# Batched token normalisation, modulation and two-layer network in split float32r precision

A Trainium2 kernel in raw Bass, and a series of changes to it. Each change is traced through the code, then its result is given.

The kernel runs 16 batches of 512 tokens through five instruction queues: a first chunk, `chunk(1)`, a hardware loop and a last chunk. PE makes modulation factors in `made_ps`, accumulates the first layer in `hid_ps` and the second in `o_ps`. ACT copies operands into float32r high parts, DVE subtracts to get low parts and does the normalisation arithmetic, Pool gathers rows and computes inverse deviations, and SP loads and stores. Counting semaphores carry every cross-engine order, most of them compared with a value that grows with the batch number. Each queue also holds its own calls in line: the Trainium skill ("TensorE: Matmul & The Clock Gate") states that the ScalarE and VectorE queues are strict FIFO and that matmuls start and end in program order.

## The inputs

The reference program's inputs, by name, type and shape:

~~~text
x: float32 [16, 512, 512]
itok_BxS_0_999: int32 [16, 512]
itok_BxS_0_4: int32 [16, 512]
cond_512: float32 [16, 256]
cond_64: float32 [16, 64]
fside_Bx32_0: float32 [16, 32]
mask_BxS_ik0: int32 [16, 512]
L0_cond_pw_g: float32 [500, 512]
L0_cond_pw_b: float32 [500, 512]
L0_cond_cp_g: float32 [5, 512]
L0_cond_cp_b: float32 [5, 512]
L0_cond_tm_g: float32 [5, 512]
L0_cond_tm_b: float32 [5, 512]
L0_cond_ms_g: float32 [3, 512]
L0_cond_ms_b: float32 [3, 512]
L0_cond_mem_W1: float32 [256, 512]
L0_cond_mem_b1: float32 [512]
L0_cond_mem_W2: float32 [512, 512]
L0_cond_mem_b2: float32 [512]
L0_cond_mem_g: float32 [512]
L0_cond_mem_be: float32 [512]
L0_cond_noi_W1: float32 [64, 512]
L0_cond_noi_b1: float32 [512]
L0_cond_noi_W2: float32 [512, 512]
L0_cond_noi_b2: float32 [512]
L0_cond_noi_g: float32 [512]
L0_cond_noi_be: float32 [512]
L0_cond_res_W1: float32 [32, 512]
L0_cond_res_b1: float32 [512]
L0_cond_res_W2: float32 [512, 512]
L0_cond_res_b2: float32 [512]
L0_cond_res_g: float32 [512]
L0_cond_res_be: float32 [512]
L0_cond_int_W1: float32 [3072, 512]
L0_cond_int_b1: float32 [512]
L0_cond_int_W2: float32 [512, 512]
L0_cond_int_b2: float32 [512]
L0_cond_int_g: float32 [512]
L0_cond_int_be: float32 [512]
L0_cond_aw: float32 [6]
~~~

## The kernel

This version passes the check below. Parts that the changes do not touch are left out, as marked.

~~~python
from contextlib import ExitStack
import numpy as np
import concourse.bass as bass
from concourse import mybir
from concourse.alu_op_type import AluOpType as ALU
BATCHES, TOKENS, D = 16, 512, 512
P = 128
TT = TOKENS // P
FT = D // P
KT = 4 * FT
PAIRS = KT // 2
SLOTS = 4
STAGE = 6
EPS = 1e-5
NETS = 3
NR = NETS * 32
ORDER = [("x", f) for f in range(FT)]
for _f in range(FT):
    ORDER += [("t", _f), ("s", _f)]
ORDER += [("h", f) for f in range(FT)]
MODS = KT - FT
TS0, H0 = 2, 6
WARM = (18, 4)
HI, LO, AGAIN, SCL = 0, 32, 64, 16
def build(nc, x, xT, ids, pid, small, small_at, tm_g, ms_g, rows, net_vecs, pw, cp, W1s, W2s, int_W1, int_W2, out):
    f32, f32r, i32 = mybir.dt.float32, mybir.dt.float32r, mybir.dt.int32
    ACT = mybir.ActivationFunctionType
    AX = mybir.AxisListType
    x_v = x.rearrange("b (p t) d -> b p t d", t=TT)
    out_v = out.rearrange("b (p t) d -> b p t d", t=TT)
    stats_dram = nc.dram_tensor("token_stats", (2, P, 2 * TT), f32, kind="Internal").ap()
    with ExitStack() as ctx:
        def sb(name, shape, dt=f32):
            return ctx.enter_context(nc.sbuf_tensor(name, shape, dt))
        def sem(name):
            return ctx.enter_context(nc.semaphore(name))
# ... lines 37 to 43 left out
        with ExitStack() as before:
            v_ring = before.enter_context(nc.sbuf_tensor("v_ring", [P, SLOTS, 2, TOKENS], f32))
        cat_lo = sb("cat_lo", [P, SLOTS, 2, TOKENS], f32r)
        with ExitStack() as prologue:
            def scratch(name, shape, dt=f32):
                return prologue.enter_context(nc.sbuf_tensor(name, shape, dt))
# ... lines 50 to 55 left out
        with ExitStack() as before:
            z_sb = before.enter_context(nc.sbuf_tensor("z_sb", [P, FT, TOKENS], f32))
        hid_lo = sb("hid_lo", [P, FT, TOKENS], f32r)
        w1_hi = sb("w1_hi", [P, KT, D], f32r)
        with ExitStack() as before:
            w1_raw = before.enter_context(nc.sbuf_tensor("w1_raw", [P, KT, D], f32))
        w1_lo = sb("w1_lo", [P, KT, D], f32r)
        with ExitStack() as before:
            keep = before.enter_context(nc.sbuf_tensor("keep", [P, NETS * FT, D], f32))
# ... lines 65 to 69 left out
        with ExitStack() as before:
            net_b2 = before.enter_context(nc.sbuf_tensor("net_b2", [NR, D], f32))
# ... lines 72 to 103 left out
        def part(name, *dims):
            at, n = small_at[name]
            v = small_sb[:, at:at + n]
            return v.rearrange("p (a b) -> p a b", b=dims[0]) if dims else v
        w_mix, ident, cls_val = part("aw"), part("identity"), part("class_of")
        b1_cols, ib1_cols = part("b1T"), part("ib1T")
# ... lines 110 to 113 left out
        hid_ps = ctx.enter_context(nc.psum_tensor("hid_ps", [P, FT, D], f32))
        made_ps = ctx.enter_context(nc.psum_tensor("made_ps", [P, 2, TOKENS], f32))
        o_ps = ctx.enter_context(nc.psum_tensor("o_ps", [P, 2, D], f32))
# ... lines 117 to 151 left out
        net_silu = sem("net_silu")
        net_stats = sem("net_stats")
        net_ve = sem("net_ve")
        net_rs = sem("net_rs")
# ... lines 156 to 225 left out
        def wait(eng, s, value):
            if not isinstance(value, int) or value > 0:
                eng.wait_ge(s, value)
        tiles = []
# ... lines 230 to 232 left out
        SOURCE = {"h": 0, "t": 1, "s": 5}
        NET = [add(W1s[0], c * P) for c in range(2)] + [add(W1s[n], 0, W1s[n].shape[0]) for n in (1, 2)]
        NETW2 = [add(W2s[n], k * P) for k in range(FT) for n in range(NETS)]
        W2 = [add(int_W2, k * P) for k in range(FT)]
        PE_TILES = NET + NETW2
        MOD = [-1 - i for i in range(MODS)]
        ACT_TILES = MOD + W2
        DVE_TILES = MOD + W2
# ... lines 241 to 255 left out
        def _(sp):
# ... lines 257 to 269 left out
            def keep_load(k):
                for j in range(NETS):
                    row = (2 + j) * D + k * P
                    sp.dma_start(keep[:, NETS * k + j, :], int_W1[row:row + P, :]
                                 ).then_inc((sum_in if j == 0 else sum_more_in)[k], 16)
            def spread_stats(b):
                sp.wait_ge(x_packed, 4 * b + 2)
# ... lines 277 to 328 left out
            for n in W2:
                stage_load(n)
            def chunk(b, first=False, last=False):
                if not (first or last):
                    load_x(b + 1)
                    load_ids(b + 1)
                    load_xT(b + 1)
                if not first:
                    store(b - 1, 0)
                if not last:
                    spread_stats(b + 1)
                if first:
                    sp.wait_ge(batch_rows, 1)
                    sp.dma_start(rows_bc[:, :, :], rows.partition_broadcast(P)).then_inc(rows_bc_in, 16)
                if not first:
                    for t in range(1, TT):
                        store(b - 1, t)
            chunk(0, first=True)
            chunk(1)
            with sp.Fori(0, BATCHES - 3) as i:
# ... lines 349 to 356 left out
        def _(pool):
            def rstd(stat_sem, stat_count, ve, ve_sem, rs, rs_sem, mv, cols, nth):
# ... lines 359 to 361 left out
                pool.tensor_tensor(rs[:, cols], ve[:, cols], minus_half[:, cols], ALU.pow).then_inc(rs_sem, 1)
            def x_rstd(b):
                if isinstance(b, int) and b == 1:
                    pool.wait_ge(dev_diag, 1)
                    pool.wait_ge(rest_diag, 1)
                else:
                    wait(pool, stats_out, 16 * (b - 1))
                rstd(xaggr, TT * (b + 1), xve, xve_done, xrs, xrs_done, xmv, slice(0, TT), b + 1)
                pool.nop(nofuse=True)
                if not (isinstance(b, int) and b == 0):
                    pool.tensor_copy(x_pack[:, 0, 0, :], xmv[:, :, 0]).then_inc(x_packed, 1)
                    pool.tensor_copy(x_pack[:, 1, 0, :], xmv[:, :, 0]).then_inc(x_packed, 1)
                pool.wait_ge(xrs_done, b + 1)
                pool.tensor_tensor(split[:, 0, :], xrs[:, :], split_by[:, :], ALU.mult).then_inc(xsplit, 1)
                pool.wait_ge(xsplit, 2 * b + 1)
                pool.tensor_tensor(split[:, 1, :], split[:, 0, :], xrs[:, :], ALU.subtract).then_inc(xsplit, 1)
                pool.wait_ge(xsplit, 2 * b + 2)
                pool.tensor_tensor(x_pack[:, 0, 1, :], split[:, 0, :], split[:, 1, :], ALU.subtract).then_inc(x_packed, 1)
                pool.wait_ge(x_packed, 4 * b + 1)
                pool.tensor_tensor(x_pack[:, 1, 1, :], xrs[:, :], x_pack[:, 0, 1, :], ALU.subtract).then_inc(x_packed, 1)
            def path_ids(b):
                for t in range(TT):
                    wait(pool, rows_in[t], 16 * b)
                pool.nop(nofuse=True)
                pool.tensor_copy(path_now[:, :], row_ids[:, bass.ds(b * 2 * TT, TT)]).then_inc(path_ready, 1)
                pool.wait_ge(path_ready, b + 1)
                pool.nop(nofuse=True)
# ... lines 389 to 395 left out
            def gather(b, t):
                wait(pool, yscaled, TT * (b - 1) + t + 1)
                pool.nop(nofuse=True)
                pool.indirect_dma_start(pw_rows[:, t, :], None, pw[:, :],
                                        bass.IndirectOffsetOnAxis(ap=path_now[:, t:t + 1], axis=0)
                                        ).then_inc(rows_in[t], 16)
# ... lines 402 to 407 left out
            def y_rstd(b, t):
                rstd(yaggr, TT * b + t + 1, yve, yve_done, yrs, yrs_done, ymv, slice(t, t + 1), TT * b + t + 1)
            def out_rstd(b, t):
                rstd(faggr, TT * b + t + 1, fve, fve_done, frs, frs_done, fmv, slice(t, t + 1), TT * b + t + 1)
            def add_x(b, t):
                pool.wait_ge(out_ready, TT * b + t + 1)
                pool.nop(nofuse=True)
                pool.dma_start(r_sb[:, t, :], x_v[b][:, t, :], accum_op=ALU.add).then_inc(added[t], 16)
            def net_rstd():
                pool.wait_ge(net_stats, 1)
                pool.tensor_tensor(nrs[0:NR, 0:1], nmv[0:NR, 1:2], eps_col[0:NR, 0:1], ALU.add).then_inc(net_ve, 1)
                pool.wait_ge(net_ve, 1)
                pool.tensor_tensor(nrs[0:NR, 1:2], nrs[0:NR, 0:1], minus_half[0:NR, 0:1], ALU.pow).then_inc(net_rs, 1)
# ... lines 421 to 425 left out
            pool.memset(split_by[:, :], 4097.0).then_inc(half_ready, 1)
            pool.memset(net_hidT[:, :, :], 0.0).then_inc(cols_cleared, 1)
            pool.memset(mT[:, :, :], 0.0).then_inc(cols_cleared, 1)
            pool.memset(cat_lo[:, 3, 0, 0:P // 2].bitcast(f32), 1.0).then_inc(sel_ready, 1)
            pool.memset(cat_lo[:, 3, 0, P // 2:P + P // 2].bitcast(f32), 0.0).then_inc(sel_ready, 1)
            pool.memset(cat_lo[:, 3, 0, P + P // 2:2 * P].bitcast(f32), 1.0).then_inc(sel_ready, 1)
            pool.wait_ge(cols_cleared, 3)
            pool.wait_ge(half_ready, 3)
            pool.wait_ge(sel_ready, 4)
            x_rstd(0)
            pool.wait_ge(row_ids_in, 16)
            path_ids(0)
            class_ids(0)
            for t in range(TT):
                gather(0, t)
            for t in range(TT):
                gather_class(0, t)
            for t in range(TT):
                y_rstd(0, t)
            def chunk(b, first=False, last=False):
                if first:
                    net_rstd()
                    x_rstd(b + 1)
                if not last:
                    path_ids(b + 1)
                    gather(b + 1, 0)
                    gather(b + 1, 1)
                if not first:
                    for t in (2, 3):
                        gather_class(b, t)
                    for t in (2, 3):
                        y_rstd(b, t)
                if not last:
                    gather(b + 1, 2)
                    gather(b + 1, 3)
                    class_ids(b + 1)
                if not first:
                    out_rstd(b - 1, 0)
                    add_x(b - 1, 0)
                    out_rstd(b - 1, 1)
                if not (first or last):
                    x_rstd(b + 1)
                if not first:
                    add_x(b - 1, 1)
                    out_rstd(b - 1, 2)
                    add_x(b - 1, 2)
                    out_rstd(b - 1, 3)
                if not last:
                    gather_class(b + 1, 0)
                    gather_class(b + 1, 1)
                if not first:
                    add_x(b - 1, 3)
                if not last:
                    y_rstd(b + 1, 0)
                    y_rstd(b + 1, 1)
            chunk(0, first=True)
            chunk(1)
            with pool.Fori(0, BATCHES - 3) as i:
# ... lines 484 to 499 left out
        def _(act):
# ... lines 501 to 506 left out
            def w_high(i):
                j = SOURCE[ORDER[i][0]]
                act.wait_ge(mod_in[i - FT], 16)
                act.activation(w1_hi[:, i, :], w1_raw[:, i, :], ACT.Copy, scale=w_mix[:, j:j + 1]).then_inc(act_used, 1)
# ... lines 511 to 515 left out
            def nets_rows():
                act.wait_ge(pe_used, count(PE_TILES, NET[-1]))
                act.activation(net_h[:, :], o_ps[0:NR, 0, :], ACT.Copy).then_inc(net_hid_rows, 1)
            def nets_silu():
                act.wait_ge(net_hid_turned, 1)
                act.wait_ge(cols_cleared, 2)
                for i in range(NETS * FT):
                    at = i % FT * NR + i // FT * 32
                    act.activation(net_hidT[:, i, 0:BATCHES], o_ps[:, 0, at:at + BATCHES],
                                   ACT.Silu, bias=b1_cols[:, i:i + 1]).then_inc(net_silu, 1)
            def mean_diagonal():
                act.wait_ge(xaggr, TT)
                for t in range(TT):
                    act.activation(mean_on[:, t * P:(t + 1) * P], ident, ACT.Copy,
                                   scale=xmv[:, t, 0:1]).then_inc(mean_diag, 1)
            def rest_diagonal():
                act.wait_ge(x_packed, 2)
                for t in range(TT):
                    ins = act.activation(dev_on[1][:, t * P:(t + 1) * P], ident, ACT.Copy, scale=x_pack[:, 1, 1, t:t + 1])
                ins.then_inc(rest_diag, 1)
            def class_high():
                act.wait_ge(class_summed, 1)
                act.wait_ge(net_stats, 1)
                act.activation(class_bias[:, :], o_ps[:, 1, :], ACT.Copy).then_inc(class_bias_hi, 1)
            def batch_copy():
                act.wait_ge(batch_summed, 1)
                act.activation(net_h[:, :], o_ps[0:NR, 1, :], ACT.Copy).then_inc(batch_rows, 1)
            def x_high(b, i):
                act.wait_ge(xT_half_in if isinstance(b, int) and b == 0 and i == 0 else xT_in, 16 * (b + 1))
                wait(act, used, 6 * (b - 1) + 5 + i)
                act.activation(cat_hi[:, slot(i), :, :], xc[:, 2 * i:2 * i + 2, :], ACT.Copy).then_inc(x_hi_done, 1)
            def ts_high(b, j):
                act.wait_ge(v_done, FT * b + j + 1)
                act.activation(cat_hi[:, slot(TS0 + j), :, :], v_ring[:, slot(TS0 + j), :, :], ACT.Copy).then_inc(ts_hi_done, 1)
            def h_high(b, i):
                act.wait_ge(filled, 6 * b + FT + i + 1)
                act.wait_ge(used, 6 * b + 3 + i)
                act.activation(cat_hi[:, slot(H0 + i), :, :], made_ps[:, :, :], ACT.Copy).then_inc(h_hi_done, 1)
            def y_hat(b, t):
                act.wait_ge(yscaled, TT * b + t + 1)
                act.wait_ge(yrs_done, TT * b + t + 1)
                act.activation(y_sb[:, t, :], y_sb[:, t, :], ACT.Copy, scale=yrs[:, t:t + 1]).then_inc(yhat_done, 1)
            def hidden(b, h):
# ... lines 559 to 562 left out
            def hidden_high(b, i):
                act.wait_ge(z_done, FT * b + 2 * i + 2)
                act.activation(hid_hi[:, 2 * i:2 * i + 2, :], z_sb[:, 2 * i:2 * i + 2, :], ACT.Copy).then_inc(hid_hi_done, 1)
# ... lines 566 to 574 left out
            act.wait_ge(table_in, 16 * 6)
            act.activation(class_tab[:, :, :], tab_raw, ACT.Copy).then_inc(tab_hi_done, 1)
            sum_high(0)
            sum_first(1)
            x_high(0, 1)
            sum_high(1)
            sum_first(2)
            mean_diagonal()
            sum_high(2)
            sum_first(3)
            rest_diagonal()
            sum_high(3)
            def first_chunk():
                w_high(4)
                w_high(5)
                ts_high(0, 0)
                nets_rows()
                w_high(6)
                w_high(7)
                ts_high(0, 1)
                nets_silu()
                w_high(8)
                w_high(9)
                w_high(10)
                w_high(11)
                ts_high(0, 2)
                w_high(12)
                w_high(13)
                w_high(14)
                w_high(15)
                ts_high(0, 3)
                for t in range(TT):
                    y_hat(0, t)
                h_high(0, 0)
                class_high()
                h_high(0, 1)
                x_high(1, 0)
                x_high(1, 1)
                batch_copy()
                for k in range(FT):
                    w2_high(k)
                act.wait_ge(batch_bias_ready, FT)
                for h in range(FT):
                    hidden(0, h)
            def chunk(b, last=False):
                hidden_high(b - 1, 0)
                ts_high(b, 0)
                hidden_high(b - 1, 1)
                y_hat(b, 0)
                y_hat(b, 1)
                ts_high(b, 1)
                ts_high(b, 2)
                y_hat(b, 2)
                y_hat(b, 3)
                ts_high(b, 3)
                h_high(b, 0)
                if not last:
                    x_high(b + 1, 0)
                h_high(b, 1)
                if not last:
                    x_high(b + 1, 1)
                    for h in range(FT):
                        hidden(b, h)
            def last_hidden(h):
                hidden(BATCHES - 1, h)
                act.wait_ge(z_done, FT * (BATCHES - 1) + h + 1)
                act.activation(hid_hi[:, h, :], z_sb[:, h, :], ACT.Copy).then_inc(last_hi_done, 1)
            first_chunk()
            chunk(1)
            with act.Fori(0, BATCHES - 3) as i:
                chunk(i + 2)
            chunk(BATCHES - 1, last=True)
            for h in range(FT):
                last_hidden(h)
        @block.vector
        def _(dve):
            def link(ins):
                links[0] += 1
                ins.then_inc(dve_chain, 1)
                dve.wait_ge(dve_chain, links[0])
            def x_stats(b, t):
                if t == 0:
                    dve.wait_ge(x_in, 16 * (b + 1))
                dve.bn_stats(xst[:, t, :], x_sb[:, t, :]).then_inc(xstat, 1)
                dve.wait_ge(xstat, TT * b + t + 1)
                dve.nop(nofuse=True)
                dve.bn_aggr(xmv[:, t, :], xst[:, t, :]).then_inc(xaggr, 1)
            def x_low(b, i):
                dve.wait_ge(x_hi_done, 2 * b + i + 1)
                dve.tensor_tensor(cat_lo[:, slot(i), :, :], xc[:, 2 * i:2 * i + 2, :],
                                  cat_hi[:, slot(i), :, :].bitcast(f32), ALU.subtract).then_inc(x_lo_done, 1)
            def stats_here(b):
                for v in range(2):
                    dve.wait_ge(stats_in[v], 16 * b)
            def centre(b):
                dve.wait_ge(x_lo_done, 2 * (b + 1))
                stats_here(b)
                mean = stats_bc[:, :, 0, :].rearrange("q p t -> q t p").unsqueeze(1).to_broadcast([P, FT, TT, P])
                v = xc[:, :, :].rearrange("q f (t p) -> q f t p", t=TT)
                dve.tensor_tensor(v, v, mean, ALU.subtract).then_inc(centred, FT)
            def centre_tile(f):
                dve.wait_ge(x_lo_done, f // 2 + 1)
                dve.wait_ge(mean_spread, 1)
                dve.tensor_tensor(xc[:, f, :], xc[:, f, :], mean_ps, ALU.subtract).then_inc(centred, 1)
            def onehot_first():
                dve.wait_ge(ids_in, 16)
                dve.tensor_scalar(onehot[:, :], ids_sb[:, :], cls_val[:, 0:1], None, ALU.is_equal).then_inc(onehot_ready, 1)
            def scaled_first():
                dve.wait_ge(ids_in, 16)
                dve.wait_ge(dev_spread, 1)
                dve.scalar_tensor_tensor(scaled[:, :], ids_sb[:, :], cls_val[:, 0:1], dev_ps,
                                         ALU.is_equal, ALU.mult).then_inc(scaled_ready, 1)
            def onehots(b):
                dve.wait_ge(ids_in, 16 * (b + 1))
                if isinstance(b, int) and b == 1:
                    dve.wait_ge(biased, FT - 1)
                    dve.wait_ge(hid_done, 1)
                else:
                    wait(dve, used, 6 * (b - 1) + 1)
                dve.tensor_scalar(onehot[:, :], ids_sb[:, :], cls_val[:, 0:1], None, ALU.is_equal).then_inc(onehot_ready, 1)
                stats_here(b)
                wait(dve, filled, 6 * (b - 1) + FT)
                dve.scalar_tensor_tensor(scaled[:, :].rearrange("q (t p) -> q t p", t=TT),
                                         ids_sb[:, :].rearrange("q (t p) -> q t p", t=TT), cls_val[:, 0:1],
                                         stats_bc[:, :, 1, :].rearrange("q p t -> q t p"),
                                         ALU.is_equal, ALU.mult).then_inc(scaled_ready, 1)
            def ts_mult(b, j):
                dve.wait_ge(filled, 6 * b + j + 1)
                if j == 0 or (isinstance(b, int) and b == 0):
                    dve.wait_ge(centred, FT * b + (j + 1 if isinstance(b, int) and b == 0 else FT))
                if j < 2:
                    wait(dve, hid_done, FT * b)
                else:
                    dve.wait_ge(used, 6 * b + j - 1)
                dve.tensor_tensor(v_ring[:, slot(TS0 + j), :, :], made_ps[:, :, :],
                                  xc[:, j:j + 1, :].to_broadcast([P, 2, TOKENS]), ALU.mult).then_inc(v_done, 1)
            def ts_low(b, j):
                dve.wait_ge(ts_hi_done, FT * b + j + 1)
                dve.tensor_tensor(cat_lo[:, slot(TS0 + j), :, :], v_ring[:, slot(TS0 + j), :, :],
                                  cat_hi[:, slot(TS0 + j), :, :].bitcast(f32), ALU.subtract).then_inc(ts_lo_done, 1)
            def h_low(b, i):
                dve.wait_ge(h_hi_done, 2 * b + i + 1)
                dve.tensor_tensor(cat_lo[:, slot(H0 + i), :, :], made_ps[:, :, :],
                                  cat_hi[:, slot(H0 + i), :, :].bitcast(f32), ALU.subtract).then_inc(h_lo_done, 1)
            def y_mul(b, t):
                dve.wait_ge(rows_in[t], 16 * (b + 1))
                dve.wait_ge(xrs_done, b + 1)
                wait(dve, filled, 6 * b)
                dve.scalar_tensor_tensor(y_sb[:, t, :], x_sb[:, t, :], xmv[:, t, 0:1], pw_rows[:, t, 0:D],
                                         ALU.subtract, ALU.mult).then_inc(ymul, 1)
            def y_add(b, t):
                n = TT * b + t + 1
                dve.wait_ge(ymul, n)
                dve.scalar_tensor_tensor(y_sb[:, t, :], y_sb[:, t, :], xrs[:, t:t + 1], pw_rows[:, t, D:2 * D],
                                         ALU.mult, ALU.add).then_inc(yadd, 1)
                dve.wait_ge(yadd, n)
                dve.bn_stats(yst[:, t, :], y_sb[:, t, :]).then_inc(ystat, 1)
                dve.wait_ge(ystat, n)
                dve.nop(nofuse=True)
                dve.bn_aggr(ymv[:, t, :], yst[:, t, :]).then_inc(yaggr, 1)
            def y_norm(b, t):
                n = TT * b + t + 1
                dve.wait_ge(yaggr, n)
                dve.wait_ge(class_rows_in[t], 16 * (b + 1))
                dve.scalar_tensor_tensor(y_sb[:, t, :], y_sb[:, t, :], ymv[:, t, 0:1], pw_rows[:, t, 0:D],
                                         ALU.subtract, ALU.mult).then_inc(yscaled, 1)
# ... lines 741 to 761 left out
            def offset_x(t):
                dve.wait_ge(ymul, TT * BATCHES)
                dve.tensor_tensor(x_sb[:, t, :], x_sb[:, t, :], be_bc, ALU.add).then_inc(x_offset, 1)
            def last_stats(t):
                n = TT * (BATCHES - 1) + t + 1
                dve.wait_ge(second_done, n)
                dve.bn_stats(fst[:, t, :], last_ps[t]).then_inc(fstat, 1)
                dve.wait_ge(fstat, n)
                dve.nop(nofuse=True)
                dve.bn_aggr(fmv[:, t, :], fst[:, t, :]).then_inc(faggr, 1)
                dve.wait_ge(faggr, n)
                dve.wait_ge(out_ready, n - 2)
                dve.scalar_tensor_tensor(o_sb[:, t % 2, :], last_ps[t], fmv[:, t, 0:1], g_bc,
                                         ALU.subtract, ALU.mult).then_inc(fnum, 1)
            def last_sum(t):
                n = TT * (BATCHES - 1) + t + 1
                dve.wait_ge(fnum, n)
                dve.wait_ge(frs_done, n)
                dve.wait_ge(x_offset, t + 1)
                dve.wait_ge(stored[t], 16 * (BATCHES - 1))
                dve.scalar_tensor_tensor(r_sb[:, t, :], o_sb[:, t % 2, :], frs[:, t:t + 1], x_sb[:, t, :],
                                         ALU.mult, ALU.add).then_inc(out_ready, 1)
# ... lines 784 to 812 left out
            def w_low(i):
                n, j = MOD[i - FT], SOURCE[ORDER[i][0]]
                dve.wait_ge(act_used, count(ACT_TILES, n))
                dve.scalar_tensor_tensor(w1_lo[:, i, :], w1_raw[:, i, :], w_mix[:, j:j + 1],
                                         w1_hi[:, i, :].bitcast(f32), ALU.mult, ALU.subtract).then_inc(dve_used, 1)
# ... lines 818 to 836 left out
            def class_rows():
                dve.wait_ge(class_bias_hi, 1)
                dve.tensor_tensor(class_bias[AGAIN:AGAIN + 32, :], o_ps[AGAIN:AGAIN + 32, 1, :],
                                  class_bias[AGAIN:AGAIN + 32, :].bitcast(f32),
                                  ALU.subtract).then_inc(class_bias_ready, 1)
            def nets_stats():
                dve.wait_ge(pe_used, count(PE_TILES, NETW2[-1]))
                dve.wait_ge(net_rows_in, 16 * 3)
                link(dve.tensor_tensor(net_h[:, :], o_ps[0:NR, 0, :], net_b2[:, :], ALU.add))
                link(dve.bn_stats(nst[0:NR, :], net_h[:, :]))
                dve.bn_aggr(nmv[0:NR, :], nst[0:NR, :]).then_inc(net_stats, 1)
            def nets_norm():
                dve.wait_ge(net_rs, 1)
                link(dve.scalar_tensor_tensor(net_h[:, :], net_h[:, :], nmv[0:NR, 0:1], net_g[:, :],
                                              ALU.subtract, ALU.mult))
                dve.scalar_tensor_tensor(net_h[:, :], net_h[:, :], nrs[0:NR, 1:2], net_be,
                                         ALU.mult, ALU.add).then_inc(m_rows, 1)
            def nets_weigh():
                dve.wait_ge(net_turned, 1)
                turned = o_ps[:, 0, 0:FT * NR].rearrange("p (k q) -> p k q", q=NR)
                for n in range(NETS):
                    cols = slice(32 * n, 32 * n + BATCHES)
                    dve.tensor_scalar(mT[:, :, cols], turned[:, :, cols], w_mix[:, 2 + n:3 + n], None,
                                      ALU.mult).then_inc(mT_ready, 1)
            def add_b1():
                dve.wait_ge(batch_turned, 1)
                for h in range(FT):
                    dve.tensor_scalar(batch_bias[:, h, :], o_ps[:, 0, h * BATCHES:(h + 1) * BATCHES],
                                      ib1_cols[:, h:h + 1], None, ALU.add).then_inc(batch_bias_ready, 1)
# ... lines 866 to 874 left out
            def first_chunk():
                class_columns()
                x_low(0, 0)
                sum_blocks(0)
                x_stats(0, 0)
                sum_low(0)
                x_stats(0, 1)
                x_stats(0, 2)
                x_stats(0, 3)
                sum_blocks(1)
                tab_low()
                sum_low(1)
                x_low(0, 1)
                sum_blocks(2)
                dev_diagonal()
                sum_low(2)
                sum_blocks(3)
                scaled_first()
                sum_low(3)
                centre_tile(0)
                w_low(4)
                w_low(5)
                ts_mult(0, 0)
                onehot_first()
                centre_tile(1)
                ts_low(0, 0)
                ts_mult(0, 1)
                w_low(6)
                w_low(7)
                centre_tile(2)
                ts_low(0, 1)
                centre_tile(3)
                w_low(8)
                w_low(9)
                dve.wait_ge(tables_ready, 1)
                y_mul(0, 0)
                y_mul(0, 1)
                ts_mult(0, 2)
                y_mul(0, 2)
                y_mul(0, 3)
                ts_low(0, 2)
                w_low(10)
                w_low(11)
                y_add(0, 0)
                y_add(0, 1)
                ts_mult(0, 3)
                y_add(0, 2)
                y_add(0, 3)
                ts_low(0, 3)
                w_low(12)
                for t in range(TT):
                    y_norm(0, t)
                w_low(13)
                w_low(14)
                w_low(15)
                nets_stats()
                h_low(0, 0)
                class_rows()
                nets_norm()
                h_low(0, 1)
                for t in range(TT):
                    x_stats(1, t)
                x_low(1, 0)
                nets_weigh()
                x_low(1, 1)
                y_mul(1, 0)
                y_mul(1, 1)
                centre(1)
                add_b1()
                onehots(1)
            def chunk(b, last=False):
                ts_mult(b, 0)
                hidden_low(b - 1, 0)
                ts_low(b, 0)
                hidden_low(b - 1, 1)
                if isinstance(b, int) and b == 1:
                    for k in range(FT):
                        w2_low(k)
                    y_add(b, 0)
                    y_add(b, 1)
                    y_norm(b, 0)
                    y_norm(b, 1)
                    dve.wait_ge(rows_bc_in, 16)
                y_mul(b, 2)
                y_mul(b, 3)
                ts_mult(b, 1)
                y_add(b, 2)
                ts_low(b, 1)
                y_add(b, 3)
                y_norm(b, 2)
                ts_mult(b, 2)
                y_norm(b, 3)
                ts_low(b, 2)
                out_stats(b - 1, 0, o_ps[:, 0, :])
                if not last:
                    x_stats(b + 1, 0)
                    x_stats(b + 1, 1)
                ts_mult(b, 3)
                out_sum(b - 1, 0)
                ts_low(b, 3)
                out_stats(b - 1, 1, o_ps[:, 1, :])
                if not last:
                    x_stats(b + 1, 2)
                    x_stats(b + 1, 3)
                out_sum(b - 1, 1)
                out_stats(b - 1, 2, o_ps[:, 0, :])
                h_low(b, 0)
                out_sum(b - 1, 2)
                if not last:
                    x_low(b + 1, 0)
                h_low(b, 1)
                out_stats(b - 1, 3, o_ps[:, 1, :])
                if not last:
                    onehots(b + 1)
                    y_mul(b + 1, 0)
                    y_mul(b + 1, 1)
                out_sum(b - 1, 3)
                if not last:
                    x_low(b + 1, 1)
                    centre(b + 1)
                    y_add(b + 1, 0)
                    y_add(b + 1, 1)
                    y_norm(b + 1, 0)
                    y_norm(b + 1, 1)
            first_chunk()
            chunk(1)
            with dve.Fori(0, BATCHES - 3) as i:
                chunk(i + 2)
            chunk(BATCHES - 1, last=True)
            for t in range(TT):
                offset_x(t)
            for h in range(FT):
                last_low(h)
            for t in range(TT):
                last_stats(t)
                if t > 0:
                    last_sum(t - 1)
            last_sum(TT - 1)
        @block.tensor
        def _(pe):
            def nets_hidden():
                for c in range(NETS + 1):
                    n, depth = max(c - 1, 0), tiles[NET[c]][1]
                    stage_wait(pe, NET[c])
                    pe.matmul(o_ps[32 * n:32 * n + 32, 0, :], sT[0:depth, c, :], stage[NET[c] % STAGE][0:depth, :],
                              start=(c != 1), stop=(c != 0)).then_inc(pe_used, 1)
            def nets_hidden_turn():
                pe.wait_ge(net_hid_rows, 1)
                for k in range(FT):
                    ins = pe.transpose(o_ps[:, 0, k * NR:(k + 1) * NR], net_h[:, k * P:(k + 1) * P], ident[0:NR, 0:NR])
                ins.then_inc(net_hid_turned, 1)
            def class_sum(i):
                if i == 0:
                    pe.wait_ge(cols_ready, 9)
                pe.wait_ge(dve_used, count(DVE_TILES, MOD[i]))
                pe.matmul(o_ps[:, 1, :], class_cols[:, i, :], w1_hi[:, FT + i, :], start=(i == 0), stop=False)
                ins = pe.matmul(o_ps[:, 1, :], class_cols[:, i, :], w1_lo[:, FT + i, :], start=False, stop=(i == MODS - 1))
                if i == MODS - 1:
                    ins.then_inc(class_summed, 1)
            def nets_output(i):
                if i == 0:
                    pe.wait_ge(cols_cleared, 2)
                    pe.wait_ge(net_silu, NETS * FT)
                k, n = i // NETS, i % NETS
                stage_wait(pe, NETW2[i])
                pe.matmul(o_ps[32 * n:32 * n + 32, 0, :], net_hidT[:, n * FT + k, :], stage[NETW2[i] % STAGE],
                          start=(k == 0), stop=(k == FT - 1)).then_inc(pe_used, 1)
            def nets_turn():
                pe.wait_ge(m_rows, 1)
                for k in range(FT):
                    ins = pe.transpose(o_ps[:, 0, k * NR:(k + 1) * NR], net_h[:, k * P:(k + 1) * P], ident[0:NR, 0:NR])
                ins.then_inc(net_turned, 1)
# ... lines 1047 to 1056 left out
            def batch_turn():
# ... lines 1058 to 1061 left out
                ins.then_inc(batch_turned, 1)
            def fill(b, j):
                if j == 0:
                    wait(pe, h_lo_done, 2 * b)
                    pe.wait_ge(scaled_ready, b + 1)
                    if isinstance(b, int) and b == 0:
                        pe.wait_ge(tables_ready, 1)
                else:
                    pe.wait_ge(v_done, FT * b + j)
                for i in range(2):
                    ins = pe.matmul(made_ps[:, i, :], class_tab[:, i, j * P:(j + 1) * P], scaled[:, :],
                                    start=True, stop=True)
                ins.then_inc(filled, 1)
            def fill_h(b, i):
                if i == 0:
                    pe.wait_ge(v_done, FT * (b + 1))
                    pe.wait_ge(yhat_done, TT * (b + 1))
                else:
                    pe.wait_ge(h_lo_done, 2 * b + 1)
                for half in range(2):
                    f = 2 * i + half
                    for t in range(TT):
                        ins = pe.transpose(made_ps[:, half, t * P:(t + 1) * P], y_sb[:, t, f * P:(f + 1) * P], ident)
                ins.then_inc(filled, 1)
# ... lines 1086 to 1094 left out
            def pair_ready(b, n):
                if n < TS0:
                    pe.wait_ge(x_lo_done, 2 * b + n + 1)
                elif n < H0:
                    pe.wait_ge(ts_lo_done, FT * b + n - TS0 + 1)
            def pair(b, n):
                pair_ready(b, n)
                for k in (2 * n, 2 * n + 1):
                    if isinstance(b, int) and b == 0:
                        pe.wait_ge(dve_used, count(DVE_TILES, MOD[k - FT]))
                    for h in range(FT):
                        ins = first_part(k, h)
                ins.then_inc(used, 1)
            def first_pair(b):
                pair_ready(b, 0)
                pe.wait_ge(onehot_ready, b + 1)
                for h in range(FT):
                    pe.wait_ge(z_done, FT * (b - 1) + h + 1)
                    bias(h, start=True)
                    first_part(0, h)
                    ins = first_part(1, h)
                ins.then_inc(used, 1)
# ... lines 1117 to 1151 left out
            def last_pairs(b, h):
                if h == 0:
                    pe.wait_ge(h_lo_done, 2 * b + 1)
                first_part(KT - 4, h)
                first_part(KT - 3, h)
                if h == 0:
                    pe.wait_ge(h_lo_done, 2 * b + 2)
                first_part(KT - 2, h)
                if h == 0 and isinstance(b, int) and b == 0:
                    first_part(KT - 1, h, stop=False)
                    pe.wait_ge(class_bias_ready, 1)
                    for i in range(1, FT):
                        bias(i).then_inc(biased, 1)
                    bias(0, stop=True).then_inc(hid_done, 1)
                else:
                    first_part(KT - 1, h, stop=True).then_inc(hid_done, 1)
            def second(b, t):
                if t == 0:
                    pe.wait_ge(hid_lo_done, 2 * (b + 1))
                    if isinstance(b, int) and b == 0:
                        pe.wait_ge(dve_used, len(DVE_TILES))
                wait(pe, o_done, TT * b + t - 1)
                cols = slice(t * P, (t + 1) * P)
                acc = o_ps[:, t % 2, :]
                for k in range(FT):
                    pe.matmul(acc, hid_hi[:, k, cols], w2_hi[:, k, :], start=(k == 0), stop=False)
                    pe.matmul(acc, hid_lo[:, k, cols], w2_hi[:, k, :], start=False, stop=False)
                    ins = pe.matmul(acc, hid_hi[:, k, cols], w2_lo[:, k, :], start=False, stop=(k == FT - 1))
                ins.then_inc(second_done, 1)
# ... lines 1181 to 1194 left out
            def first_chunk():
                pe.wait_ge(sel_ready, 1)
                warm(WARM[0])
                x_high_part(0)
                x_low_part(0)
                warm(WARM[1])
                x_high_part(1)
                x_low_part(1)
                mean_first()
                x_high_part(2)
                x_low_part(2)
                dev_first()
                x_high_part(3)
                fill(0, 0)
                x_low_part(3)
                nets_hidden()
                fill(0, 1)
                pair(0, 2)
                nets_hidden_turn()
                fill(0, 2)
                pair(0, 3)
                for i in range(6):
                    nets_output(i)
                fill(0, 3)
                pair(0, 4)
                pair(0, 5)
                for i in range(6, NETS * FT):
                    nets_output(i)
                for i in range(6):
                    class_sum(i)
                fill_h(0, 0)
                for i in range(6, MODS):
                    class_sum(i)
                fill_h(0, 1)
                last_pairs(0, 0)
                nets_turn()
                last_pairs(0, 1)
                for i in range(NETS * FT):
                    batch_sum(i)
                last_pairs(0, 2)
                batch_turn()
                last_pairs(0, 3)
            def chunk(b, last=False):
                if isinstance(b, int) and b == 1:
                    first_pair(b)
                    fill(b, 0)
                else:
                    fill(b, 0)
                    first_pair(b)
                fill(b, 1)
                pair(b, 1)
                second(b - 1, 0)
                fill(b, 2)
                pair(b, 2)
                second(b - 1, 1)
                fill(b, 3)
                pair(b, 3)
                second(b - 1, 2)
                pair(b, 4)
                fill_h(b, 0)
                half_pair(b, 5, 0)
                fill_h(b, 1)
                half_pair(b, 5, 1)
                second(b - 1, 3)
                for h in range(FT):
                    last_pairs(b, h)
                if last:
                    for t in range(TT):
                        last_second(t)
            first_chunk()
            chunk(1)
            with pe.Fori(0, BATCHES - 3) as i:
                chunk(i + 2)
            chunk(BATCHES - 1, last=True)
_NETS = ["mem", "noi", "res"]
def kernel(**inputs):
    import concourse.bacc as bacc
    from concourse.bass_utils import run_bass_kernel_spmd
    nc = bacc.Bacc("TRN2", target_bir_lowering=False, num_devices=1)
    arrays = {}
    def put(name, a):
        a = np.ascontiguousarray(a)
        arrays[name] = a
        return nc.dram_tensor(name, a.shape, mybir.dt.from_np(a.dtype), kind="ExternalInput").ap()
# ... lines 1279 to 1320 left out
    args = dict(
# ... lines 1322 to 1335 left out
        out=nc.dram_tensor("out", (BATCHES, TOKENS, D), mybir.dt.float32, kind="ExternalOutput").ap(),
# ... lines 1337 to 1341 left out
~~~

## The check

Each version is built for the chip and then run in the instruction-level simulator with its race detector on. The run must end, and the outputs must be finite and agree with the reference within bounds. A version can fail by a data race (a PSUM bank conflict among them), a semaphore race, a deadlock, NaN or inf, wrong values, a read of memory that it has not written, or a refusal by the build. The simulator fills memory that was never written with NaN and refuses most reads of bytes that still belong to an earlier tile.

## Change 1, to the kernel above

~~~diff
--- before.py
+++ after.py
@@ -903,6 +903,7 @@
                 w_low(7)
                 centre_tile(2)
                 ts_low(0, 1)
+                onehot_first()
                 centre_tile(3)
                 w_low(8)
                 w_low(9)
@@ -916,11 +917,11 @@
                 w_low(10)
                 w_low(11)
                 y_add(0, 0)
+                ts_mult(0, 3)
                 y_add(0, 1)
-                ts_mult(0, 3)
+                ts_low(0, 3)
                 y_add(0, 2)
                 y_add(0, 3)
-                ts_low(0, 3)
                 w_low(12)
                 for t in range(TT):
                     y_norm(0, t)
~~~

The change adds a second `onehot_first()` call to the vector engine's `first_chunk()` and moves `ts_mult(0, 3)` and `ts_low(0, 3)` earlier among the `y_add` calls. Two things are to be checked: whether `onehot_ready` reaches the value `first_pair(1)` waits for only once `onehots(1)` has written `onehot`, and whether `ts_low(0, 3)` can get its `ts_hi_done` count without `y_add(0, 2)` or `y_add(0, 3)`.

`onehot_first()` ends in `.then_inc(onehot_ready, 1)`, and DVE now issues it twice: after `ts_mult(0, 0)` and after `ts_low(0, 1)`. `onehot_ready` is 2 before `onehots(1)`, the last call of that chunk, adds its own 1. On PE, `pe.wait_ge(onehot_ready, b + 1)` in `first_pair(1)` asks for 2, so batch 0's two increments satisfy it.

The other waits there do not reach `onehots(1)` either. `x_lo_done` 3 comes from `x_low(1, 0)`, earlier on DVE. `z_done` comes from ACT's `hidden(0, h)` calls, which sit behind `batch_bias_ready`, raised by `add_b1()`, one call before `onehots(1)`. The `bias(h, start=True)` matmul therefore reads `onehot` with nothing ordering it after the `tensor_scalar` write of `onehots(1)`. That is a data race, and batch 0's classes can enter batch 1.

`ts_low(0, 3)` waits for `ts_hi_done` 4, `ts_high(0, 3)` for `v_done` 4, and `ts_mult(0, 3)` for `filled` 4, `centred` 4 and `used` 2. The `y_add` calls raise `yadd`, `ystat` and `yaggr`, which are not among these counts, so this place holds.

Verdict: it fails with a data race.

Result: the version failed with a data race.

~~~text
RaceCondition: Single-core race (core 0)
READ(onehot) without proper synchronization with prior op WRITE(onehot) which is DVE instruction #114, but this READ is only synchronized with DVE instructions through #113.
Prior Instruction I-1402 : DVE TensorScalarPtr wait:S[hid_done]>=1 out=[dt.float32r@onehot_set:[[512, 128], [1, 512]]] in=[dt.int32@ids_sb_set:[[512, 128], [1, 512]], dt.float32@small_sb_set+134:[[355, 128], [1, 1]]] op0=AluOpType.is_equal reverse0=False op1=AluOpType.bypass reverse1=False apply_transpose=False is_tensor_scalar_addr=False is_scalar_tensor_tensor=False is_tensor_tensor_scan=False negate_second_output=False  update:S[onehot_ready]++1
[cut]
~~~

## Change 2, to the kernel above

~~~diff
--- before.py
+++ after.py
@@ -443,13 +443,13 @@
             for t in range(TT):
                 y_rstd(0, t)
             def chunk(b, first=False, last=False):
-                if first:
-                    net_rstd()
-                    x_rstd(b + 1)
                 if not last:
                     path_ids(b + 1)
                     gather(b + 1, 0)
                     gather(b + 1, 1)
+                if first:
+                    net_rstd()
+                    x_rstd(b + 1)
                 if not first:
                     for t in (2, 3):
                         gather_class(b, t)
@@ -592,9 +592,9 @@
                 w_high(6)
                 w_high(7)
                 ts_high(0, 1)
-                nets_silu()
                 w_high(8)
                 w_high(9)
+                nets_silu()
                 w_high(10)
                 w_high(11)
                 ts_high(0, 2)
@@ -606,8 +606,8 @@
                 for t in range(TT):
                     y_hat(0, t)
                 h_high(0, 0)
+                h_high(0, 1)
                 class_high()
-                h_high(0, 1)
                 x_high(1, 0)
                 x_high(1, 1)
                 batch_copy()
@@ -685,6 +685,9 @@
                 dve.scalar_tensor_tensor(scaled[:, :], ids_sb[:, :], cls_val[:, 0:1], dev_ps,
                                          ALU.is_equal, ALU.mult).then_inc(scaled_ready, 1)
             def onehots(b):
+                onehot_next(b)
+                scaled_next(b)
+            def onehot_next(b):
                 dve.wait_ge(ids_in, 16 * (b + 1))
                 if isinstance(b, int) and b == 1:
                     dve.wait_ge(biased, FT - 1)
@@ -692,6 +695,7 @@
                 else:
                     wait(dve, used, 6 * (b - 1) + 1)
                 dve.tensor_scalar(onehot[:, :], ids_sb[:, :], cls_val[:, 0:1], None, ALU.is_equal).then_inc(onehot_ready, 1)
+            def scaled_next(b):
                 stats_here(b)
                 wait(dve, filled, 6 * (b - 1) + FT)
                 dve.scalar_tensor_tensor(scaled[:, :].rearrange("q (t p) -> q t p", t=TT),
@@ -916,32 +920,34 @@
                 w_low(10)
                 w_low(11)
                 y_add(0, 0)
+                ts_mult(0, 3)
                 y_add(0, 1)
-                ts_mult(0, 3)
+                ts_low(0, 3)
                 y_add(0, 2)
                 y_add(0, 3)
-                ts_low(0, 3)
                 w_low(12)
                 for t in range(TT):
                     y_norm(0, t)
                 w_low(13)
+                nets_stats()
+                h_low(0, 0)
                 w_low(14)
                 w_low(15)
-                nets_stats()
-                h_low(0, 0)
+                x_stats(1, 0)
+                h_low(0, 1)
+                nets_norm()
                 class_rows()
-                nets_norm()
-                h_low(0, 1)
-                for t in range(TT):
+                for t in range(1, TT):
                     x_stats(1, t)
                 x_low(1, 0)
                 nets_weigh()
                 x_low(1, 1)
+                onehot_next(1)
                 y_mul(1, 0)
                 y_mul(1, 1)
+                add_b1()
                 centre(1)
-                add_b1()
-                onehots(1)
+                scaled_next(1)
             def chunk(b, last=False):
                 ts_mult(b, 0)
                 hidden_low(b - 1, 0)
@@ -1005,11 +1011,14 @@
                 offset_x(t)
             for h in range(FT):
                 last_low(h)
-            for t in range(TT):
-                last_stats(t)
-                if t > 0:
-                    last_sum(t - 1)
-            last_sum(TT - 1)
+            last_stats(0)
+            last_stats(1)
+            last_sum(0)
+            last_stats(2)
+            last_sum(1)
+            last_sum(2)
+            last_stats(3)
+            last_sum(3)
         @block.tensor
         def _(pe):
             def nets_hidden():
@@ -1213,19 +1222,19 @@
                 nets_hidden_turn()
                 fill(0, 2)
                 pair(0, 3)
+                fill(0, 3)
                 for i in range(6):
                     nets_output(i)
-                fill(0, 3)
                 pair(0, 4)
                 pair(0, 5)
                 for i in range(6, NETS * FT):
                     nets_output(i)
+                fill_h(0, 0)
                 for i in range(6):
                     class_sum(i)
-                fill_h(0, 0)
+                fill_h(0, 1)
                 for i in range(6, MODS):
                     class_sum(i)
-                fill_h(0, 1)
                 last_pairs(0, 0)
                 nets_turn()
                 last_pairs(0, 1)
~~~

The change reorders first-chunk work on four engines, splits `onehots` into `onehot_next` and `scaled_next`, and reorders the closing `last_stats` and `last_sum` calls. Two things are to be checked: whether everything `net_rstd()` now follows on Pool completes without `nets_norm()`, and whether the waits linking `fill_h(0, 1)`, `h_low(0, 0)`, `w_low(15)`, `class_sum`, `class_high` and `class_rows` form no cycle.

`path_ids(1)` waits for 16 on each `rows_in[t]`, supplied by the `gather(0, t)` calls ahead of `chunk(0, first=True)`. `gather(1, 0)` and `gather(1, 1)` wait for `yscaled` 1 and 2, raised by `y_norm(0, 0)` and `y_norm(0, 1)`. DVE issues both before `nets_stats()` and `nets_norm()`, so Pool reaches `net_rstd()` and raises `net_rs` without `nets_norm()`. `x_rstd(1)`, whose `xaggr` 8 needs calls after `nets_norm()`, stays behind `net_rstd()`.

On PE, `nets_output(11)` and then `fill_h(0, 0)` precede every `class_sum`. The first releases `nets_stats()`. The second brings `filled` to 5 for `h_high(0, 0)`, whose `used` 3 is covered by `pair(0, 2)` to `pair(0, 5)`. `h_low(0, 0)` completes, and `w_low(14)` and `w_low(15)` follow.

`class_sum(5)` needs only `w_low(9)`. `fill_h(0, 1)` then takes `h_lo_done` 1, and `class_sum(11)` takes the increment of `w_low(15)`. `h_high(0, 1)` gets `filled` 6, `class_high()` gets `class_summed` besides the earlier `net_stats`, and `class_rows()` gets `class_bias_hi` last. `onehot_next(1)` takes `biased` 3 and `hid_done` 1 from `last_pairs(0, 0)`, whose `h_lo_done` 2 and `class_bias_ready` come from earlier DVE calls, and `last_stats(3)` takes `out_ready` 62 from `last_sum(1)`, still issued before it. Each of these waits is met by an earlier step, so no cycle forms.

Verdict: it passes the check.

Result: the version passed the check.

## Change 3, to the kernel above

~~~diff
--- before.py
+++ after.py
@@ -606,8 +606,8 @@
                 for t in range(TT):
                     y_hat(0, t)
                 h_high(0, 0)
+                h_high(0, 1)
                 class_high()
-                h_high(0, 1)
                 x_high(1, 0)
                 x_high(1, 1)
                 batch_copy()
@@ -620,13 +620,22 @@
                 hidden_high(b - 1, 0)
                 ts_high(b, 0)
                 hidden_high(b - 1, 1)
-                y_hat(b, 0)
-                y_hat(b, 1)
-                ts_high(b, 1)
-                ts_high(b, 2)
-                y_hat(b, 2)
-                y_hat(b, 3)
-                ts_high(b, 3)
+                if isinstance(b, int) and b == 1:
+                    ts_high(b, 1)
+                    y_hat(b, 0)
+                    y_hat(b, 1)
+                    ts_high(b, 2)
+                    ts_high(b, 3)
+                    y_hat(b, 2)
+                    y_hat(b, 3)
+                else:
+                    y_hat(b, 0)
+                    y_hat(b, 1)
+                    ts_high(b, 1)
+                    ts_high(b, 2)
+                    y_hat(b, 2)
+                    y_hat(b, 3)
+                    ts_high(b, 3)
                 h_high(b, 0)
                 if not last:
                     x_high(b + 1, 0)
~~~

The change puts `h_high(0, 1)` ahead of `class_high()` on the scalar engine and, for batch 1 only, issues `ts_high(1, 1)` ahead of `y_hat(1, 0)` and `y_hat(1, 1)`, and `ts_high(1, 3)` ahead of `y_hat(1, 2)` and `y_hat(1, 3)`. Two things are to be checked: whether `h_high(0, 1)` can get its `filled` count without `class_bias_hi`, and whether `ts_mult(1, 3)`, which `ts_high(1, 3)` awaits through `v_done`, completes without `y_hat(1, 2)` or `y_hat(1, 3)`.

`h_high(0, 1)` waits for `filled` 6 and `used` 4. `pair(0, 2)` to `pair(0, 5)` raise `used` four times, and `fill_h(0, 1)` is the sixth fill. It waits for `h_lo_done` 1 from `h_low(0, 0)`, fed by `h_high(0, 0)`, which ACT issues first. DVE issues `h_low(0, 0)` before `class_rows()`, the call that waits for `class_bias_hi`. The `class_sum` calls ahead of `fill_h(0, 1)` need DVE only through `w_low(15)`, also earlier. `filled` 6 arrives without `class_bias_hi`.

`ts_mult(1, 3)` waits for `filled` 10 and `used` 8. `fill(1, 3)` is the tenth fill and needs `v_done` 7 from `ts_mult(1, 2)`. `pair(0, 2)` to `pair(0, 5)`, `first_pair(1)` and `pair(1, 1)` to `pair(1, 3)` alone raise `used` eight times.

`ts_mult(1, 1)`, which `ts_high(1, 1)` awaits, asks for `filled` 8 and `hid_done` 4, and no `y_hat` call of batch 1 feeds either. Ahead of `ts_mult(1, 3)` on DVE, `ts_low(1, 2)` needs `ts_high(1, 2)`, which as before follows `y_hat(1, 0)` and `y_hat(1, 1)` but neither later `y_hat` call. Their `yscaled` 5 and 6 come from `y_norm` calls before `ts_mult(1, 1)`. `yhat_done` 8 is awaited by `fill_h(1, 0)`, after `pair(1, 4)` on PE. So `v_done` 8 comes without `y_hat(1, 2)` or `y_hat(1, 3)`.

Verdict: it passes the check.

Result: the version passed the check.
